# A change to a kernel

A Trainium2 kernel in raw Bass. Each change is traced through the code before it is run; then its result is given, and at the end why.

## The inputs

From the reference program:

~~~python
kernel_name = 'mk_gps_d1_gnn_r32_a7fd4b'
~~~

The reference program's inputs, by name, type and shape:

~~~text
x: float32 [10000, 512]
src: int32 [10000]
dst: int32 [10000]
L0_gnn_label: int32 [1]
L0_gnn_W1_l: float32 [512, 512]
L0_gnn_W1_r: float32 [512, 512]
L0_gnn_b1: float32 [512]
L0_gnn_W2_l: float32 [512, 512]
L0_gnn_W2_r: float32 [512, 512]
L0_gnn_b2: float32 [512]
L0_mix_w_qkv: float32 [512, 1536]
L0_mix_proj_mat: float32 [8, 64, 64]
L0_mix_w_proj: float32 [512, 512]
L0_mix_b_proj: float32 [512]
L0_ffn_Wr: float32 [512, 8]
L0_ffn_br: float32 [8]
L0_ffn_W1: float32 [8, 512, 64]
L0_ffn_b1: float32 [8, 64]
L0_ffn_W2: float32 [8, 64, 512]
L0_ffn_b2: float32 [8, 512]
~~~

## The kernel

This version passes the check below. Parts that the changes do not touch are left out, as marked.

~~~python
from contextlib import ExitStack
import concourse.bass as bass
from concourse import mybir
P = 128
D = 512
KC = D // P
TG = 4
GROUP = TG * P
N = 10000
NG = 4 * -(-N // (4 * GROUP))
NP = NG * GROUP
NT = NG * TG
PAIRS = NG // 2
TRASH = NP - P
HEADS, HD = 8, 64
EXP, EH = 8, 64
SLOTS = 21
AW = 520
LOW = 32
STACK = LOW + EXP
# ... lines 21 to 27 stand in the diff
ACT = mybir.ActivationFunctionType
F32 = mybir.dt.float32
F32R = mybir.dt.float32r
I32 = mybir.dt.int32
U32 = mybir.dt.uint32
def need(eng, sem, value):
    if not (isinstance(value, int) and value <= 0):
        eng.wait_ge(sem, value)
def active(t, lag, count):
    return not isinstance(t, int) or 0 <= t - lag < count
def turns(eng, body, tail, head=1, last=0, skip=0):
    for k in range(skip, 8 * head):
        body(k // 8, k % 8)
    with eng.Fori(head, PAIRS - last) as it:
        for k in range(8):
            body(it, k)
    for k in range(8 * last):
        body(PAIRS - last + k // 8, k % 8)
    for k in range(tail):
        body(PAIRS, k)
def group_turns(eng, body, tail, head=1, last=0):
# ... lines 49 to 57 left out
def quad_turns(eng, body, tail, last=0):
# ... lines 59 to 77 left out
def build(nc, x, src, dst, w1lT, w1rT, b1, w2lT, w2rT, b2, wqT, wkT, wv, pmat, wproj, bproj,
          wr, br, f1, fb1, f2, fb2, ident_in, tri_in, bmask_in, hmask_in, trash_in, expand_in,
          consts_in, pad_in, out):
    with ExitStack() as ctx:
        def sb(name, shape, dt=F32):
            return ctx.enter_context(nc.sbuf_tensor(name, shape, dt))
        def sem(name):
            return ctx.enter_context(nc.semaphore(name))
        def split_d(name, shape):
            return [nc.dram_tensor(f"{name}_{n}_d", shape, F32) for n in ("high", "low")]
# ... lines 88 to 92 left out
        agg2_d = nc.dram_tensor("agg2_d", [NP, D], F32)
        y_d = nc.dram_tensor("y_d", [NP, D], F32)
        part_d = nc.dram_tensor("part_d", [NG, P, TG * D], F32)
        b2_d = nc.dram_tensor("b2_d", [2, EXP * D], F32)
        xs_d = nc.dram_tensor("xs_d", [EXP * REG, AW], F32)
        agg1_g = agg1_d.ap().rearrange("(g p j) w -> g p (j w)", p=P, j=TG)
        agg2_g = agg2_d.ap().rearrange("(g p j) w -> g p (j w)", p=P, j=TG)
# ... lines 100 to 104 left out
        bank = [ctx.enter_context(nc.psum_tensor(f"bank{i}", [P, D], F32)) for i in range(8)]
        ident = sb("ident", [P, P])
# ... lines 107 to 111 left out
        bias = sb("bias", [P, D])
# ... lines 113 to 117 left out
        def at(name, first, count=1, dt=F32, shape=None):
            return nc.alloc_sbuf_tensor_at(name, shape or [P, count, TG, D], dt,
                                           offset=base + int(first * TG * D * 4))
        def halves(name, first, count=1):
# ... lines 122 to 140 left out
        mqz, mx_ = halves("qz", 5, 2), at("m_x", 10, 2)
        phq = [at("phi_q0", 18), at("phi_q1", 4)]
        w1s = at("W1_split", 19, dt=F32R, shape=[P, EXP, KC, 2, EH])
        W1x = at("W1x", 0, dt=F32R, shape=[P, EXP * KC * P + 3 * P])
        W2a, W2b = at("W2_twice", 16, dt=F32R, shape=[P, EXP, D]), at("W2_low_b2", 19, dt=F32R, shape=[P, EXP, D])
        rp = [at(f"r_part{i}", s, shape=[P, TG, D]) for i, s in enumerate((18, 10, 11, 14))]
        ra = [at(f"r_agg{i}", s, shape=[P, TG, D]) for i, s in enumerate((4, 2, 3, 15))]
        rows = at("r_rows", 5, shape=[P, 4, TG, AW])
        rxn, rxT = at("r_xn", 13, shape=[P, 2, D]), at("r_xnT", 13.5, shape=[P, 2, KC, P])
        b2raw, b2s = at("b2_raw", 13, shape=[P, D]), at("b2_halves", 13.25, dt=F32R, shape=[P, D])
# ... lines 151 to 162 stand in the diff
        cn, nt = word("r_count", 1472, [EXP], I32), word("r_tiles_i", 1480, [EXP], I32)
        ntf, until, jump = (word(f"r_{n}", 1488 + 8 * i, [EXP]) for i, n in enumerate(("tiles", "until", "jump")))
        place = word("r_place_i", 1512, [4, TG, 1], I32)
        xh = word("x_relu", 1536, [2, 2, P], F32R)
        past, gone = at("x_past", 13, shape=[P, EXP - 1, XT]), at("x_gone", 13.3125, shape=[P, EXP - 1, XT])
        tabf = at("x_table_f", 13.625, shape=[P, 2, XT])
        tabE, tabS = (at(f"x_table{i}", 13.75 + 0.0625 * i, dt=I32, shape=[P, XT]) for i in range(2))
        xs, xo = at("x_rows", 5, shape=[P, 16, AW]), at("x_out", 10, shape=[P, 4, D])
        xn = at("x_xn", 2.25, shape=[P, 2, D])
        xT_ = [at("x_xnT_high", 2.75, dt=F32R, shape=[P, 2, KC, P]), at("x_xnT_low", 3.25, dt=F32R, shape=[P, 2, KC, P])]
# ... lines 173 to 221 left out
        a_phi, a_ph, a_pl = sem("key_phi"), sem("key_phi_high"), sem("key_phi_low")
        a_T, a_ks = sem("key_outer_summed"), sem("key_summed")
# ... lines 224 to 232 stand in the diff
        b_tr, b_ev, b_al = sem("hid_transposed"), sem("hid_aggT"), sem("hid_aggT_low")
        b_h, b_hs, b_th = sem("hid_h"), sem("hid_h_sum"), sem("hid_tanh")
        b_hh, b_hl = sem("hid_h_high"), sem("hid_h_low")
        b_y, b_yo = sem("hid_y"), sem("hid_y_out")
        m_ph, m_ht, m_x, m_st = (pair(n) for n in ("mix_phi_in", "mix_hT_in", "mix_x_in", "mix_stored"))
# ... lines 238 to 240 left out
        m_p, m_po = sem("mix_product"), sem("mix_part")
        r_in = [sem(f"r_part_and_agg_in{k}") for k in range(4)]
# ... lines 243 to 249 stand in the diff
        x_sc = [sem(f"x_scattered{k}") for k in range(4)]
        x_xn, x_tr, x_ev, x_lo = sem("x_xn"), sem("x_transposed"), sem("x_xnT_high"), sem("x_xnT_low")
# ... lines 252 to 260 left out
        def need_apart(eng, sem, value):
            need(eng, sem, value)
            if not isinstance(value, int):
                eng.sem_inc(s_past[eng.engine], 1)
# ... lines 265 to 270 left out
        def kpn(w):
            return w.rearrange("(c p) n -> p c n", p=P)
        LAG = ({"gather": 2, "stats": 4, "norm": 5, "build": 5, "high": 5, "sum": 6, "scatter": 7},
# ... lines 274 to 280 stand in the diff
        def edge_steps(turn, k):
            t = 8 * turn + k
            if isinstance(t, int) and t < 32:
# ... lines 284 to 292 left out
        def edge_load(sp, ph, turn, b):
# ... lines 294 to 296 left out
            for to, of in ((esrc[:, b, :], src_g[g]), (edst[:, b, :], dst_g[g]),
                           (erow[:, b, :], dst_row[g].to_broadcast([P, GROUP]))):
                sp.dma_start(to, of).then_inc(e_in[b], 16)
# ... lines 300 to 306 left out
        def edge_gather(pool, ph, turn, k, table, skip=0):
# ... lines 308 to 310 left out
        def edge_scatter(pool, ph, turn, k, agg, width):
            it = item(ph, turn, k, "scatter")
            if it:
# ... lines 314 to 318 left out
                pool.indirect_dma_start(agg, bass.IndirectOffsetOnAxis(ap=eidx[:, j, 0:1], axis=0),
                                        O[:, j, 0:width], None, compute_op=ALU.add).then_inc(e_sc, 16)
        def edge_build(dve, ph, turn, k):
# ... lines 322 to 326 left out
            if j == 0:
                dve.wait_ge(e_in[b], 48 * (ph * PAIRS + turn1 + 1))
# ... lines 329 to 335 left out
            dve.scalar_tensor_tensor(Sj[:, :], row, dstf[:, b, j:j + 1], tri[:, :], ALU.is_equal,
                                     ALU.mult, accum_out=cnt[:, j:j + 1]).then_inc(e_cnt, 1)
# ... lines 338 to 344 left out
            dve.scalar_tensor_tensor(eidx[:, j, :], cnt1[:, j:j + 1], todump[:, b, j:j + 1],
                                     dstf[:, b, j:j + 1], ALU.mult, ALU.add).then_inc(e_s, 1)
# ... lines 347 to 392 left out
        def _(sp):
            for to, of in ((wkTs[:, 0], kpn(wkT)), (wqTs[:, 0], kpn(wqT))):
                sp.dma_start(to, of).then_inc(s_wk, 16)
# ... lines 396 to 402 left out
            for to, of in consts:
                sp.dma_start(to, of).then_inc(s_w, 16)
            for o in (0, LOW):
                sp.dma_start(low[o:o + HEADS, 0, :], expand_in.rearrange("e c p -> e (c p)")).then_inc(s_w, 16)
            sp.dma_start(raw[:, 0], kpn(splits[0][0])).then_inc(s_raw, 16)
# ... lines 408 to 412 left out
            for to, of in late:
                sp.dma_start(to, of).then_inc(s_late, 16)
            sp.wait_ge(s_prep, 5)
            def nodes(turn, k):
# ... lines 417 to 432 left out
                if active(g, 0, NG) and j == 3:
                    sp.dma_start(agg2_g[g].rearrange("p (q w) -> p q w", w=D),
                                 zs[:, None, :].bitcast(F32).to_broadcast([P, TG, D])).then_inc(s_z2, 16)
                if isinstance(t, int) and t in split_end:
# ... lines 437 to 443 left out
                    if i + 1 < len(splits):
                        sp.dma_start(raw[:, 0], kpn(splits[i + 1][0])).then_inc(s_raw, 16)
                    else:
                        sp.dma_start(wvs[:, 0], kpn(wv)).then_inc(s_fw, 16)
                if isinstance(t, int) and t == NT - 2:
                    sp.wait_ge(a_tr, NT - TG)
                    sp.wait_ge(a_xl, NT - TG)
                    sp.dma_start(wps[:, 0], kpn(wproj)).then_inc(s_fw, 16)
# ... lines 452 to 469 left out
            def hidden(turn, b):
                g = 2 * turn + b
                end = isinstance(g, int) and g == NG
# ... lines 473 to 487 left out
                if isinstance(g, int) and g == 2:
                    sp.wait_ge(c_ml, KC)
# ... lines 490 to 494 left out
            for b in range(2):
                sp.wait_ge(b_yst[b], 16 * PAIRS)
# ... lines 497 to 499 left out
            for to, of in ((cst[:, :], consts_in),
                           (b2raw[0:EXP, :], fb2), (b2raw[LOW:STACK, :], fb2)):
                sp.dma_start(to, of).then_inc(s_craw, 16)
            def w2_in(to, twice, odd, of):
                sp.dma_start(to[HD * twice:HD * twice + HD, odd:EXP:2, :].bitcast(F32),
                             of.ap()[HD * odd:HD * odd + HD].rearrange("h (c n) -> h c n", c=KC)).then_inc(s_f, 16)
            def mix(turn, k):
                b, j = k // 4, k % 4
                g = 2 * turn + b
                known = isinstance(g, int)
                if active(g, 1, NG) and j == 0 and not (known and g < 3):
                    turn1, b1_ = lagged(turn, b, 1, 2)
                    sp.wait_ge(m_p, 4 * (g - 2))
                    sp.dma_start(flat(hT, b1_), hT_d[g - 1]).then_inc(m_ht[b1_], 16)
                if j == 1:
                    if active(g, 3, NG):
                        sp.wait_ge(m_po, 4 * (g - 2))
                        sp.dma_start(part_d[g - 3], flat(mx_, 1 - b)).then_inc(m_st[1 - b], 16)
                    if active(g, 1, NG) and not (known and g < 3):
                        turn1, b1_ = lagged(turn, b, 1, 2)
                        sp.wait_ge(m_st[b1_], 16 * turn1)
                        sp.dma_start(flat(mx_, b1_), x_g[g - 1]).then_inc(m_x[b1_], 16)
                if active(g, -1, NG) and j == 2 and not (known and g < 1):
                    turn1, b1_ = lagged(turn, b, -1, 2)
                    sp.wait_ge(m_qz, 4 * g)
                    sp.dma_start(flat(phq[b1_]), q_d[2 * turn1 + b1_]).then_inc(m_ph[b1_], 16)
                for turn_e, ke in edge_steps(turn, k):
                    if ke % 4 == 2:
                        turn1, b1_ = lagged(turn_e, ke // 4, -1, 2)
                        g1 = 2 * turn1 + b1_
                        if active(g1, 0, NG) and not (isinstance(g1, int) and g1 < 2):
# ... lines 531 to 537 stand in the diff
                    sp.wait_ge(s_b2, 3)
                    for n in range(2):
                        sp.dma_start(b2_d.ap()[n:n + 1].rearrange("a (e n) -> (a e) n", e=EXP),
                                     b2s[LOW * n:LOW * n + EXP, :].bitcast(F32)).then_inc(s_craw, 16)
                if known and g == 6 and j == 3:
                    sp.wait_ge(s_craw, 16 * 8)
                    for n in range(2):
                        sp.dma_start(W2b[HD + n:HD + n + 1, :, :].rearrange("p e n -> p (e n)").bitcast(F32),
# ... lines 546 to 569 stand in the diff
                                     f1_d[n][:]).then_inc(s_f, 16)
                if isinstance(g, int) and g == 16:
                    for twice in range(2):
                        for odd in range(2):
                            w2_in(W2a, twice, odd, f2_d[0])
            quad_turns(sp, route, 0, last=1)
# ... lines 576 to 582 stand in the diff
            sp.wait_ge(r_tb, TB)
            def expert(turn, k):
                s = 16 * turn + k
                if active(s, 0, XT):
                    need(sp, x_xn, s - 5)
                    row = sp.value_load(tabS[0:1, bass.ds(s, 1)], min_val=0, max_val=EXP * REG - P)
                    sp.dma_start(xs[:, k, :], xs_d[bass.ds(row, P), :]).then_inc(x_in[k % 8], 16)
# ... lines 590 to 593 left out
        def _(pool):
# ... lines 595 to 609 left out
            def nodes(turn, k):
# ... lines 611 to 620 left out
                if active(t, 2, NT):
                    turn2, k2 = lagged(turn, k, 2)
# ... lines 623 to 626 left out
                if active(t, 4, NT):
                    rows = 128 if not (isinstance(t, int) and t - 4 >= NT - TG) else (N - (NP - GROUP)) // TG
# ... lines 629 to 634 left out
                if isinstance(t, int) and t in quarter:
                    split(*quarter[t])
            turns(pool, nodes, 7, head=5)
            pool.wait_ge(e_sc, 16 * NT)
            for b in range(2):
                pool.wait_ge(b_yst[b], 16 * PAIRS)
            pool.wait_ge(s_z2, 16 * NG)
            def mix(turn, k):
                t = 8 * turn + k
                for te in edge_steps(turn, k):
# ... lines 645 to 651 stand in the diff
                if active(g, 3, NG):
                    k3 = (k - 3) % 4
                    need_apart(pool, r_ch, CH * (g - 2))
                    for j in range(TG):
                        pool.indirect_dma_start(xs_d.ap(), bass.IndirectOffsetOnAxis(ap=place[:, k3, j, 0:1], axis=0),
                                                rows[:, k3, j, :], None).then_inc(r_sc[k3], 16)
                if active(g, 0, NG):
                    need_apart(pool, r_x2, 13 * (g + 1))
                    pool.tensor_scalar(veps[:, :], rows[:, k, :, D + 1], EPS, None, ALU.add)
                    pool.tensor_scalar(rows[:, k, :, D + 2], rows[:, k, :, D], -1.0, None, ALU.mult).then_inc(r_v, 1)
                    pool.wait_ge(r_v, 3 * g + 1)
                    pool.tensor_tensor(rows[:, k, :, D + 1], veps[:, :], nhalf[:, :], ALU.pow).then_inc(r_v, 1)
# ... lines 664 to 676 left out
        def _(act):
# ... lines 678 to 685 left out
            def nodes(turn, k):
# ... lines 687 to 691 left out
                if active(t, 2, NT):
                    turn2, k2 = lagged(turn, k, 2)
                    act.wait_ge(a_xn, t - 1)
                    need(act, a_T, t - 5)
                    act.copy(axr[0][:, 0, k2 % 4, :], ax[:, k2 // 4, k2 % 4, :]).then_inc(a_xh, 1)
# ... lines 697 to 714 left out
                if active(t, 2, NT):
                    turn2, k2 = lagged(turn, k, 2)
# ... lines 717 to 738 left out
            turns(act, nodes, 7, head=5)
            act.wait_ge(a_T, NT)
            for i in range(KC // 2, KC):
                act.copy(K2T[:, 0, i, :], bank[i][:, :]).then_inc(c_k2, 1)
# ... lines 743 to 749 stand in the diff
            for j in range(4):
                act.wait_ge(a_qr[j], 32 * NG)
            act.wait_ge(c_ml, KC)
# ... lines 753 to 779 left out
            def mix(turn, k):
                t = 8 * turn + k
                edges = edge_steps(turn, k)
                if active(t, 1, NT) and k % 4 == 1:
                    g = 2 * turn + k // 4
                    act.wait_ge(m_z, g + 1)
                    need(act, m_zb, 4 * g)
                    act.copy(zs[0:STACK, :], pd[0:STACK, :]).then_inc(m_zh, 1)
                for te in edges[0:1]:
                    edge_high(act, 1, *te)
                if active(t, 3, NT):
                    turn3, kk = lagged(turn, k, 3)
                    act.wait_ge(m_qz, t - 2)
                    need(act, m_p, 4 * (2 * turn3 + kk // 4 - 1))
                    act.copy(mqz[0][:, kk // 4, kk % 4, :], low[:, kk % 4, :]).then_inc(m_qh, 1)
                if active(t, 4, NT):
                    turn4, kk = lagged(turn, k, 4)
                    if kk % 4 == 0:
                        act.wait_ge(m_ht[kk // 4], 16 * (turn4 + 1))
                    act.copy(mhT[0][:, kk // 4, kk % 4, :], hT[:, kk // 4, kk % 4, :]).then_inc(m_hh, 1)
                for te in edges[0:1]:
                    edge_out(act, 1, *te, bank[7][:, :])
                for te in edges[1:]:
                    edge_high(act, 1, *te)
                    edge_out(act, 1, *te, bank[7][:, :])
                if isinstance(t, int) and t == 16:
                    act.wait_ge(s_craw, 16 * 3)
                    act.copy(b2s[LOW:STACK, :], b2raw[LOW:STACK, :]).then_inc(s_b2, 1)
                    act.copy(b2s[0:EXP, :], b2raw[0:EXP, :]).then_inc(s_b2, 1)
            act.wait_ge(b_yst[1], 16 * (PAIRS - 1))
            for j, steps in enumerate(((0, 1), (2, 3), (4,), ())):
# ... lines 811 to 817 stand in the diff
                    i = 4 * (g - 1) + j
                    if j == 0:
                        act.wait_ge(r_v, 3 * g)
                    need(act, r_tr, i - 1)
                    act.activation(rxn[:, j % 2, :], rows[:, k1, j, 0:D], ACT.Identity,
                                   bias=rows[:, k1, j, D + 2:D + 3], scale=rows[:, k1, j, D + 1:D + 2]
                                   ).then_inc(r_xn, 1)
                def turned(j):
                    i = 4 * (g - 1) + j
                    act.wait_ge(r_tr, i + 1)
                    need(act, r_l, i - 1)
                    act.copy(rxT[:, j % 2, :, :], chunks(bank[j % 2])).then_inc(r_ev, 1)
                if active(g, 1, NG):
                    normal(0)
# ... lines 832 to 838 stand in the diff
                    turned(1)
# ... lines 840 to 845 stand in the diff
                if active(s, 2, XT):
                    act.wait_ge(x_tr, s - 1)
                    need(act, x_h, s - 3)
                    act.copy(xT_[0][:, b, :, :], chunks(bank[b])).then_inc(x_ev, 1)
                if active(s, 6, XT):
# ... lines 851 to 853 left out
                    act.activation(xh[0:EH, b, 1, :], bank[4 + b][0:EH, 0:P], ACT.Relu).then_inc(x_r, 1)
# ... lines 855 to 861 left out
        def _(dve):
# ... lines 863 to 870 left out
            def nodes(turn, k):
# ... lines 872 to 898 left out
                if active(t, 1, NT):
# ... lines 900 to 903 left out
                    dve.tensor_scalar(xr, xr, mv[:, s1, 0:1], rs[:, s1:s1 + 1],
                                      ALU.subtract, ALU.mult).then_inc(a_xn, 1)
# ... lines 906 to 912 left out
                if active(t, 6, NT):
                    qr = qbuf[:, 0, (k - 6) % 4, :]
                    dve.wait_ge(a_qexp, 2 * (t - 5))
                    dve.scalar_tensor_tensor(qr, bank[6][:, :], 0.0, qr, ALU.max, ALU.add).then_inc(a_qphi, 1)
                if active(t, 3, NT):
                    lo = low[:, (k - 3) % 4, :]
                    dve.wait_ge(a_exp, 2 * (t - 2))
                    dve.scalar_tensor_tensor(lo, bank[7][:, :], 0.0, lo, ALU.max, ALU.add).then_inc(a_phi, 1)
                if active(t, 2, NT):
                    turn2, k2 = lagged(turn, k, 2)
                    cols = slice(k2 % 4 * P, (k2 % 4 + 1) * P)
                    dve.wait_ge(a_ev, t - 1)
                    low_half(dve, xT[1][:, k2 // 4, :, cols], chunks(bank[5]), xT[0][:, k2 // 4, :, cols]
                             ).then_inc(a_tl, 1)
            turns(dve, nodes, 6, head=5)
            dve.wait_ge(a_T, NT)
            for i in range(KC // 2):
                dve.tensor_copy(K2T[:, 0, i, :], bank[i][:, :]).then_inc(c_k2, 1)
            dve.wait_ge(c_ks, 1)
            dve.tensor_copy(ksum[:, :], bank[4][:, 2 * P:2 * P + 2 * KC:2]).then_inc(c_ks, 1)
            dve.wait_ge(s_late, 16 * len(late))
# ... lines 934 to 940 stand in the diff
            ins.then_inc(c_ks, 1)
# ... lines 942 to 948 stand in the diff
                         ).then_inc(c_ml, 1)
            def mean(turn, b):
# ... lines 951 to 957 left out
                dve.tensor_copy(rdeg[:, bass.ds(4 * g, TG)], rd[:, b, :])
                for j in range(TG):
                    dve.tensor_scalar(agg[:, j, 0:D], agg[:, j, 0:D], rd[:, b, j:j + 1], None,
                                      ALU.mult).then_inc(b_ag, 1)
# ... lines 962 to 987 left out
            def mix(turn, k):
                t = 8 * turn + k
                if active(t, 1, NT) and k % 4 == 1:
                    g = 2 * turn + k // 4
                    dve.wait_ge(m_zh, g + 1)
                    low_half(dve, zs[LOW:STACK, :], pd[LOW:STACK, :], zs[LOW:STACK, :]).then_inc(m_zl, 1)
                if active(t, 3, NT):
                    turn3, kk = lagged(turn, k, 3)
                    dve.wait_ge(m_zb, t - 2)
                    dve.tensor_tensor(low[:, kk % 4, :], phq[kk // 4][:, 0, kk % 4, :], bank[kk % 2][:, :],
                                      ALU.mult).then_inc(m_qz, 1)
                for te in edge_steps(turn, k):
                    edge_build(dve, 1, *te)
                if active(t, 9, NT):
                    turn9, kk = lagged(turn, k, 9)
                    xr = mx_[:, kk // 4, kk % 4, :]
                    if kk % 4 == 0:
                        dve.wait_ge(m_x[kk // 4], 16 * (turn9 + 1))
                    dve.wait_ge(m_p, t - 8)
                    dve.tensor_tensor(xr, bank[4 + kk % 2][:, :], xr, ALU.add).then_inc(m_po, 1)
                if active(t, 4, NT):
                    turn4, kk = lagged(turn, k, 4)
                    dve.wait_ge(m_qh, t - 3)
                    low_half(dve, mqz[1][:, kk // 4, kk % 4, :], low[:, kk % 4, :],
                             mqz[0][:, kk // 4, kk % 4, :]).then_inc(m_ql, 1)
                    dve.wait_ge(m_hh, t - 3)
                    low_half(dve, mhT[1][:, kk // 4, kk % 4, :], hT[:, kk // 4, kk % 4, :],
                             mhT[0][:, kk // 4, kk % 4, :]).then_inc(m_hl, 1)
                if active(t, 0, NT) and k % 4 == 0:
                    g = 2 * turn + k // 4
                    dve.wait_ge(m_den, g + 1)
                    need(dve, m_zl, g)
                    dve.reciprocal(pd[0:STACK, :], bank[2][0:STACK, :]).then_inc(m_z, 1)
# ... lines 1021 to 1027 stand in the diff
            dve.tensor_copy(before[:, :], cst[:, 0:P])
            dve.tensor_copy(allp[:, :], cst[:, P:2 * P])
            dve.tensor_copy(xh[HD:P, :, 1, :], cst[HD:P, None, P:2 * P].to_broadcast([HD, 2, P]))
            def over(small):
                return small[:, :, None].to_broadcast([P, TG, EXP])
            def each(row):
                return row[:, None, :].to_broadcast([P, TG, EXP])
            def route(turn, k):
                g, k2 = 4 * turn + k, (k - 2) % 4
                n = CH * (g - 2)
                def x2(j):
# ... lines 1039 to 1042 left out
                    if j == 0:
                        dve.tensor_copy(rd[:, k % 2, :], rdeg[:, bass.ds(4 * g, TG)]).then_inc(r_x2, 1)
                        need(dve, r_sc[k], 64 * turn)
                        dve.wait_ge(r_in[k], 32 * (turn + 1))
                        dve.wait_ge(r_x2, 13 * g + 1)
                    dve.scalar_tensor_tensor(row, ra[k][:, j, :], rd[:, k % 2, j:j + 1], rp[k][:, j, :],
                                             ALU.mult, ALU.add).then_inc(r_x2, 1)
                    dve.wait_ge(r_x2, i + 1)
                    dve.bn_stats(st[:, :], row).then_inc(r_x2, 1)
# ... lines 1052 to 1087 stand in the diff
                if active(g, 2, NG):
                    best()
# ... lines 1090 to 1098 left out
            dve.wait_ge(r_ch, CH * NG)
# ... lines 1100 to 1114 left out
            made(15, dve.tensor_reduce(tabf[one, 0, :], past[one, :, :].rearrange("p e u -> p u e"),
                                       axis=mybir.AxisListType.X, op=ALU.add))
            made(16, dve.tensor_reduce(tabf[one, 1, :], gone[one, :, :].rearrange("p e u -> p u e"),
                                       axis=mybir.AxisListType.X, op=ALU.add))
# ... lines 1119 to 1122 left out
            def expert(turn, k):
                s, b = 16 * turn + k, k % 2
                if active(s, 8, XT):
# ... lines 1126 to 1132 left out
                    dve.scalar_tensor_tensor(xo[:, k % 4, :], bank[6 + b][:, :], xs[:, k8, D + 3:D + 4],
                                             xs[:, k8, 0:D], ALU.mult, ALU.add).then_inc(x_o, 1)
                if active(s, 4, XT):
# ... lines 1136 to 1143 left out
                    dve.tensor_tensor(xhs[:, b, :].rearrange("p (a h) -> p a h", a=2),
                                      bank[2 + b][:, None, 0:EH].to_broadcast([P, 2, EH]),
                                      xt1[:, b, None, :].to_broadcast([P, 2, EH]), ALU.add).then_inc(x_hs, 1)
# ... lines 1147 to 1156 left out
        def _(pe):
# ... lines 1158 to 1179 left out
            def nodes(turn, k):
# ... lines 1181 to 1200 left out
                if active(t, 2, NT):
                    turn2, k2 = lagged(turn, k, 2)
# ... lines 1203 to 1205 left out
                    turn_tile(bank[5], ax[:, k2 // 4, k2 % 4, :]).then_inc(a_tr, 1)
# ... lines 1207 to 1212 left out
                if active(t, 5, NT):
# ... lines 1214 to 1216 left out
                    first = isinstance(t, int) and t == 5
# ... lines 1218 to 1230 left out
            last.then_inc(c_ks, 1)
            pe.wait_ge(c_k2, KC)
            pe.wait_ge(c_ks, 2)
# ... lines 1234 to 1237 left out
            for c in range(KC):
                for i in range(KC):
                    last = pe.matmul(bank[4 + c][:, 0:P], wvs[:, 0, i, c * P:(c + 1) * P],
# ... lines 1241 to 1247 stand in the diff
            pe.wait_ge(c_ks, 3)
            pe.wait_ge(s_split, 4 * len(splits))
# ... lines 1250 to 1283 left out
            def spread(turn, k):
                t = 8 * turn + k
                if active(t, 2, NT):
                    turn2, k2 = lagged(turn, k, 2)
                    if k2 % 4 == 0:
                        pe.wait_ge(m_zl, 2 * turn2 + k2 // 4 + 1)
# ... lines 1290 to 1306 left out
            def mix(turn, k):
                t, b, j = 8 * turn + k, k // 4, k % 4
                late = isinstance(t, int) and t == 8
                if active(t, 0, NT) and j == 0 and not late:
                    denominators(turn, b)
                spread(turn, k)
                edges = edge_steps(turn, k)
                for te in edges[0:1]:
                    edge_pe(pe, 1, *te, bank[7][:, :])
                if active(t, 8, NT):
                    turn8, kk = lagged(turn, k, 8)
                    b8, j8 = kk // 4, kk % 4
                    if j8 == 0:
                        pe.wait_ge(m_hl, t - 8 + 4)
                        pe.wait_ge(m_ql, t - 8 + 4)
                    need(pe, m_po, t - 9)
                    pp, cols = bank[4 + j8 % 2][:, :], slice(j8 * P, (j8 + 1) * P)
                    product(pp, lambda n, c: mhT[n][:, b8, c, cols], lambda n, c: W2r[n][:, 0, c, :],
                            stop=False)
                    product(pp, lambda n, c: mqz[n][:, b8, c, cols], lambda n, c: M[n][:, 0, c, :],
                            start=False).then_inc(m_p, 1)
                if late:
# ... lines 1329 to 1335 stand in the diff
            def route(turn, k):
                g = 4 * turn + k
                def logits(j):
# ... lines 1339 to 1366 stand in the diff
                    logits(0)
                    turn_row(2)
# ... lines 1369 to 1378 left out
            def expert(turn, k):
# ... lines 1380 to 1403 left out
                if active(s, 5, XT):
                    pe.wait_ge(x_hs, 2 * (s - 4))
                    need(pe, x_rl, s - 6)
                    pe.transpose(bank[5 - b][:, 0:P], xhs[:, 1 - b, :], ident[:, :]).then_inc(x_ht, 1)
# ... lines 1408 to 1412 left out
def kernel(x, src, dst, L0_gnn_label, L0_gnn_W1_l, L0_gnn_W1_r, L0_gnn_b1, L0_gnn_W2_l, L0_gnn_W2_r,
# ... lines 1414 to 1418 left out
    def lay(a):
        return np.ascontiguousarray(a)
# ... lines 1421 to 1425 left out
    dstp = (TRASH + np.arange(NP) // TG % P).astype(np.int32)
    dstp[:N] = dst
    qkv = np.asarray(L0_mix_w_qkv)
    assert NP - N <= GROUP and N % TG == 0
    consts = np.zeros((P, CW), np.float32)
    consts[:, 0:P] = p[:, None] < p[None, :]
    consts[:, P:2 * P] = 1.0
    consts[:, 296:304] = EXP - np.arange(EXP)
    consts[:, 304:312] = np.arange(EXP) * REG
# ... lines 1435 to 1442 stand in the diff
        "b1": lay(np.asarray(L0_gnn_b1).reshape(KC, P).T),
        "w2lT": lay(np.asarray(L0_gnn_W2_l).T), "w2rT": lay(np.asarray(L0_gnn_W2_r).T),
        "b2": lay(L0_gnn_b2).reshape(1, D),
# ... lines 1446 to 1452 stand in the diff
        "ident_in": np.eye(P, dtype=np.float32),
        "tri_in": (p[None, :] < p[:, None]).astype(np.float32),
        "bmask_in": (p[None, :] // HD == p[:, None] // HD).astype(np.float32),
        "hmask_in": (np.arange(STACK)[None, None, :] % HEADS == (np.arange(KC)[None, :, None] * P
                                                                 + p[:, None, None]) // HD).astype(np.float32),
        "trash_in": (TRASH + p[:, None]).astype(np.float32),
        "expand_in": (np.arange(EXP * EH).reshape(1, KC, P) // EH
                      == np.arange(EXP)[:, None, None]).astype(np.float32),
        "consts_in": consts, "pad_in": pads,
# ... lines 1462 to 1472 left out
~~~

## The check

Each version is built for the chip and then run in the instruction-level simulator with its race detector on. The run must end, and the outputs must be finite and agree with the reference within bounds. A version can fail by a data race, a semaphore race, a deadlock, NaN or inf, wrong values, a read of memory that it has not written, or a refusal by the build. The simulator fills memory that was never written with NaN and refuses most reads of bytes that still belong to an earlier tile. The race detector takes semaphore waits and drains, with what follows from them, as order. Queue order serves between TensorE's matmuls and transposes, except in the row-tile case below; on another engine it does not order a compute instruction's write after an earlier compute instruction's read, whatever the distance. It also counts as data races, when nothing orders them, two engines on one PSUM bank and 32-partition quadrant, reads included; two matmuls from different row tiles of one tiling mode into one bank and quadrant; and two Pool instructions in which different Q7 cores both read or both write the same 16 partitions, the cores being counted from each operand's start partition. A wait on an engine's compute instruction covers its earlier compute instructions. Most reads of SBUF or PSUM bytes last written under another tensor's name are refused, padding included.

## Change 1, to the kernel above

~~~diff
--- before.py
+++ after.py
@@ -21,7 +21,7 @@
 EPS = 1e-5
 REG = NP + 2 * P
 XT = NT + EXP
-CH = 14
+CH = 13
 CW = 1120
 TB = 19
 ALU = mybir.AluOpType
@@ -151,12 +151,14 @@
         def word(name, first, shape, dt=F32):
             return nc.alloc_sbuf_tensor_at(name, [P] + shape, dt, offset=base + (12 * TG * D + first) * 4)
         cst = word("moe_constants", 0, [CW])
-        wrs, b1s = word("wr", 256, [KC, EXP]), word("b1_rows", 312, [EXP, EH])
-        brs, rev, first = word("br", 288, [EXP]), cst[:, 296:304], cst[:, 304:312]
+        wrs = word("wr", 256, [KC, EXP])
+        b1s = word("b1_rows", 312, [EXP, EH])
+        brc, rev, first = word("br", 288, [1]), cst[:, 296:304], cst[:, 304:312]
         order, idn = cst[:, 824:824 + XT], cst[:, 1040:1040 + NT]
         before, allp = word("r_before", 1120, [P], F32R), word("r_all", 912, [P], F32R)
-        lg, eq, sc, onehot, pos = (word(f"r_{n}", 1248 + 32 * i, [TG, EXP], F32R if i == 3 else F32) for i, n in
-                                   enumerate(("logit", "equal", "score", "onehot", "place")))
+        eq, sc, onehot, pos = (word(f"r_{n}", 1280 + 32 * i, [TG, EXP], F32R if i == 2 else F32) for i, n in
+                               enumerate(("equal", "score", "onehot", "place")))
+        lgT = at("r_logitsT", 9.125, shape=[P, 2, GROUP])
         mx, td, te, rt, m2, pf = (word(f"r_{n}", 1408 + 8 * i, [TG]) for i, n in
                                   enumerate(("max", "top", "top_exp", "top_r", "best", "place_f")))
         run, runi = word("r_run", 1456, [EXP]), word("r_run_i", 1464, [EXP], I32)
@@ -224,9 +226,9 @@
         a_qp, a_qexp, a_qphi = sem("query_product"), sem("query_min_exp"), sem("query_phi")
         a_rp, a_re = sem("root_product"), sem("root_out")
         a_qr = [sem(f"query_root_stored{i}") for i in range(4)]
-        c_ks, c_k2 = sem("fold_key_sums"), sem("fold_k2")
-        c_kv, c_kvc = sem("fold_kv"), sem("fold_kv_kept")
-        c_m, c_mb, c_mh, c_ml = sem("fold_m"), sem("fold_m_bias"), sem("fold_m_high"), sem("fold_m_low")
+        c_ks, c_k2 = sem("fold_key_sums_and_m_bias"), sem("fold_k2_and_kv_kept")
+        c_kv = sem("fold_kv")
+        c_m, c_mh, c_ml = sem("fold_m"), sem("fold_m_high"), sem("fold_m_low")
         b_agg, b_rin, b_yst = pair("hid_agg_in"), pair("hid_root_in"), pair("hid_y_stored")
         b_hst = sem("hid_h_stored")
         b_d, b_ag = sem("hid_degree"), sem("hid_mean")
@@ -243,7 +245,8 @@
         r_sc = [sem(f"r_scattered{k}") for k in range(4)]
         r_x2 = sem("r_rdegree_x2_stats")
         r_v = sem("r_scales")
-        r_xn, r_tr, r_ev, r_l = sem("r_xn"), sem("r_transposed"), sem("r_xnT"), sem("r_logits")
+        r_xn, r_tr, r_ev, r_l = sem("r_xn"), sem("r_transposed"), sem("r_xnT"), sem("r_logitsT")
+        r_lt, r_l2 = sem("r_logitsT_kept"), sem("r_logits")
         r_ch, r_e, r_rk = sem("r_choice"), sem("r_top_exp"), sem("r_ranked")
         r_tb, r_pad = sem("x_table"), sem("x_pads")
         x_in = [sem(f"x_rows_in{k}") for k in range(8)]
@@ -274,7 +277,7 @@
                {"gather": 0, "build": 2, "high": 2, "sum": 3, "scatter": 4})
         mix_edges, done = [], 0
         for t in range(32):
-            now = 0 if t < 6 else 1
+            now = 0 if t < 6 else 1 + (t in (12, 20, 28))
             mix_edges.append([(s // 8, s % 8) for s in range(done, done + now)])
             done += now
         ahead = done - 32
@@ -531,7 +534,7 @@
                             edge_load(sp, 1, turn1, b1_)
                 if known and g == 3 and j == 3:
                     sp.wait_ge(s_craw, 16 * 3)
-                    for to, of in ((wrs[:, :, :], kpn(wr)), (brs[:, :], br.to_broadcast([P, EXP])),
+                    for to, of in ((wrs[:, :, :], kpn(wr)), (brc[0:EXP, :], br),
                                    (b1s[:, :, :].rearrange("p e h -> p (e h)"), fb1.to_broadcast([P, EXP * EH]))):
                         sp.dma_start(to, of).then_inc(s_craw, 16)
                 if known and g == 5 and j == 3:
@@ -546,24 +549,30 @@
                                      b2_d.ap()[n:n + 1]).then_inc(s_f, 16)
                         w2_in(W2b, 0, n, f2_d[1])
             turns(sp, mix, 5, head=4, last=1)
+            def part_in(g, k):
+                sp.dma_start(rp[k][:, :, :].rearrange("p j n -> p (j n)"), part_d[g]).then_inc(r_in[k], 16)
+            def agg_in(g, k):
+                sp.dma_start(ra[k][:, :, :].rearrange("p j n -> p (j n)"), agg2_g[g]).then_inc(r_in[k], 16)
             sp.wait_ge(m_st[0], 16 * (PAIRS - 1))
             sp.wait_ge(m_qz, NT)
-            sp.dma_start(rp[0][:, :, :].rearrange("p j n -> p (j n)"), part_d[0]).then_inc(r_in[0], 16)
+            part_in(0, 0)
+            mix(PAIRS, 5)
+            mix(PAIRS + 1, 1)
+            sp.wait_ge(m_p, NT)
+            part_in(3, 3)
+            sp.wait_ge(m_st[0], 16 * PAIRS)
+            part_in(1, 1)
+            sp.wait_ge(m_st[1], 16 * PAIRS)
+            part_in(2, 2)
             sp.wait_ge(e_sc, 16 * 2 * NT)
-            sp.dma_start(ra[0][:, :, :].rearrange("p j n -> p (j n)"), agg2_g[0]).then_inc(r_in[0], 16)
-            mix(PAIRS, 5)
-            sp.wait_ge(m_p, NT)
-            sp.dma_start(ra[1][:, :, :].rearrange("p j n -> p (j n)"), agg2_g[1]).then_inc(r_in[1], 16)
-            mix(PAIRS + 1, 1)
-            sp.wait_ge(m_st[0], 16 * PAIRS)
-            sp.dma_start(rp[1][:, :, :].rearrange("p j n -> p (j n)"), part_d[1]).then_inc(r_in[1], 16)
-            sp.wait_ge(m_st[1], 16 * PAIRS)
+            for k in range(4):
+                agg_in(k, k)
             def route(turn, k):
                 g = 4 * turn + k
-                if active(g, 0, NG) and not (isinstance(g, int) and g < 2):
+                if active(g, 0, NG) and not (isinstance(g, int) and g < 4):
                     need(sp, r_x2, 13 * (g - 3) - 2)
-                    sp.dma_start(rp[k][:, :, :].rearrange("p j n -> p (j n)"), part_d[g]).then_inc(r_in[k], 16)
-                    sp.dma_start(ra[k][:, :, :].rearrange("p j n -> p (j n)"), agg2_g[g]).then_inc(r_in[k], 16)
+                    part_in(g, k)
+                    agg_in(g, k)
                 if isinstance(g, int) and g == 3:
                     for n in range(2):
                         sp.dma_start(W1x[:, TG * D * n:TG * D * (n + 1)].bitcast(F32),
@@ -576,7 +585,7 @@
             sp.wait_ge(r_tb, 1)
             for e in range(EXP):
                 end = sp.value_load(runi[0:1, e:e + 1], min_val=0, max_val=EXP * REG - P)
-                sp.dma_start(xs_d[bass.ds(end, P), :], pad_in).then_inc(r_pad, 16)
+                sp.dma_start(xs_d[bass.ds(end, P), D:AW], pad_in).then_inc(r_pad, 16)
             for k in range(4):
                 sp.wait_ge(r_sc[k], 16 * NT // 4)
             sp.wait_ge(r_pad, 16 * EXP)
@@ -645,7 +654,7 @@
                     edge_low(pool, 1, *te)
                     edge_gather(pool, 1, *te, y_d.ap())
                     edge_scatter(pool, 1, *te, agg2_d.ap(), D)
-            turns(pool, mix, 11, head=4, last=1)
+            turns(pool, mix, 8, head=4, last=1)
             pool.wait_ge(e_sc, 16 * 2 * NT)
             def route(turn, k):
                 g = 4 * turn + k
@@ -743,7 +752,7 @@
             for c in range(KC):
                 act.wait_ge(c_m, c + 1)
                 if c == 0:
-                    act.wait_ge(c_mb, 1)
+                    act.wait_ge(c_ks, 4)
                 act.copy(M[0][:, 0, c, :], m0 if c == 0 else bank[c][:, :]).then_inc(c_mh, 1)
             act.wait_ge(s_late, 16 * len(late))
             act.wait_ge(s_z2, 16 * NG)
@@ -811,7 +820,7 @@
                 y_out(PAIRS - 1, 1, j)
                 for k in steps:
                     mix(0, k)
-            turns(act, mix, 11, head=4, last=1, skip=5)
+            turns(act, mix, 8, head=4, last=1, skip=5)
             def route(turn, k):
                 g, k1 = 4 * turn + k, (k - 1) % 4
                 def normal(j):
@@ -832,7 +841,7 @@
                     normal(1)
                     turned(0)
                 if active(g, 2, NG):
-                    act.wait_ge(r_ch, CH * (g - 2) + 3)
+                    act.wait_ge(r_ch, CH * (g - 2) + 2)
                     act.activation(te[:, :], td[:, :], ACT.Exp).then_inc(r_e, 1)
                 if active(g, 1, NG):
                     normal(2)
@@ -840,6 +849,10 @@
                     normal(3)
                     turned(2)
                     turned(3)
+                    act.wait_ge(r_l, 4 * g)
+                    need(act, r_l2, g - 2)
+                    act.activation(lgT[0:EXP, 1 - k % 2, :], bank[3 - k % 2][0:EXP, :], ACT.Identity,
+                                   bias=brc[0:EXP, 0:1]).then_inc(r_lt, 1)
             quad_turns(act, route, 2)
             def expert(turn, k):
                 s, b = 16 * turn + k, k % 2
@@ -934,7 +947,7 @@
             for c in range(KC):
                 dve.wait_ge(c_kv, c + 1)
                 dve.tensor_tensor(kvT[:, c, :], bank[4 + c][:, 0:P], bmask[:, :], ALU.mult
-                                  ).then_inc(c_kvc, 1)
+                                  ).then_inc(c_k2, 1)
             dve.wait_ge(c_ks, 2)
             for c in range(KC):
                 ins = dve.tensor_scalar(KS[:, c, :], KS[:, c, :], ksum[:, c:c + 1], None, ALU.mult)
@@ -942,7 +955,7 @@
             dve.wait_ge(c_ks, 3)
             dve.wait_ge(c_m, 1)
             dve.scalar_tensor_tensor(m0, bias[:, :], KS[:, 0, 0:1], bank[0][:, :], ALU.mult, ALU.add
-                                     ).then_inc(c_mb, 1)
+                                     ).then_inc(c_ks, 1)
             for c in range(KC):
                 dve.wait_ge(c_mh, c + 1)
                 low_half(dve, M[1][:, 0, c, :], m0 if c == 0 else bank[c][:, :], M[0][:, 0, c, :]
@@ -1021,7 +1034,7 @@
                 if isinstance(t, int) and t == 17:
                     dve.wait_ge(s_b2, 1)
                     low_half(dve, b2s[LOW:STACK, :], b2raw[LOW:STACK, :], b2s[LOW:STACK, :]).then_inc(s_b2, 1)
-            turns(dve, mix, 11, head=4, last=1)
+            turns(dve, mix, 9, head=4, last=1)
             dve.wait_ge(s_craw, 16 * 8)
             dve.tensor_copy(run[:, :], first)
             dve.memset(rows[:, :, :, D:AW], 0.0)
@@ -1052,36 +1065,34 @@
                     need_apart(dve, r_x2, i + 2)
                     dve.bn_aggr(rows[:, k, j, D:D + 2], st[:, :]).then_inc(r_x2, 1)
                 def best():
-                    dve.wait_ge(r_l, 4 * (g - 1))
-                    dve.tensor_tensor(lg[:, :, :], bank[2 + 4 * (k % 2)][:, 0:TG * EXP].rearrange(
-                        "p (j e) -> p j e", j=TG), each(brs), ALU.add).then_inc(r_ch, 1)
+                    logit = bank[4 + k % 2][:, 0:TG * EXP].rearrange("p (j e) -> p j e", j=TG)
+                    dve.wait_ge(r_l2, g - 1)
+                    dve.tensor_reduce(mx[:, :], logit, axis=mybir.AxisListType.X, op=ALU.max).then_inc(r_ch, 1)
                     dve.wait_ge(r_ch, n + 1)
-                    dve.tensor_reduce(mx[:, :], lg[:, :, :], axis=mybir.AxisListType.X, op=ALU.max).then_inc(r_ch, 1)
-                    dve.wait_ge(r_ch, n + 2)
                     dve.tensor_tensor(td[:, :], mx[:, :], mx[:, :], ALU.subtract).then_inc(r_ch, 1)
-                    dve.tensor_tensor(eq[:, :, :], lg[:, :, :], over(mx), ALU.is_equal).then_inc(r_ch, 1)
+                    dve.tensor_tensor(eq[:, :, :], logit, over(mx), ALU.is_equal).then_inc(r_ch, 1)
+                    dve.wait_ge(r_ch, n + 3)
+                    dve.tensor_tensor(sc[:, :, :], eq[:, :, :], each(rev), ALU.mult).then_inc(r_ch, 1)
                     dve.wait_ge(r_ch, n + 4)
-                    dve.tensor_tensor(sc[:, :, :], eq[:, :, :], each(rev), ALU.mult).then_inc(r_ch, 1)
+                    dve.tensor_reduce(m2[:, :], sc[:, :, :], axis=mybir.AxisListType.X, op=ALU.max).then_inc(r_ch, 1)
                     dve.wait_ge(r_ch, n + 5)
-                    dve.tensor_reduce(m2[:, :], sc[:, :, :], axis=mybir.AxisListType.X, op=ALU.max).then_inc(r_ch, 1)
-                    dve.wait_ge(r_ch, n + 6)
                     dve.tensor_tensor(onehot[:, :, :], over(m2), each(rev), ALU.is_equal).then_inc(r_ch, 1)
                 def places():
                     dve.tensor_copy(rows[:, k2, :, D + 4], idn[:, bass.ds(4 * (g - 2), TG)])
                     dve.wait_ge(r_rk, g - 1)
-                    dve.tensor_tensor(pos[:, :, :], bank[3][:, 0:TG * EXP].rearrange("p (j e) -> p j e", j=TG),
+                    dve.tensor_tensor(pos[:, :, :], bank[6][:, 0:TG * EXP].rearrange("p (j e) -> p j e", j=TG),
                                       each(run), ALU.add).then_inc(r_ch, 1)
                     dve.wait_ge(r_e, g - 1)
                     dve.reciprocal(rt[:, :], te[:, :]).then_inc(r_ch, 1)
-                    dve.wait_ge(r_ch, n + 8)
+                    dve.wait_ge(r_ch, n + 7)
                     dve.tensor_tensor(pos[:, :, :], pos[:, :, :], onehot[:, :, :].bitcast(F32), ALU.mult
                                       ).then_inc(r_ch, 1)
+                    dve.wait_ge(r_ch, n + 8)
+                    dve.tensor_tensor(rows[:, k2, :, D + 3], te[:, :], rt[:, :], ALU.mult).then_inc(r_ch, 1)
                     dve.wait_ge(r_ch, n + 9)
-                    dve.tensor_tensor(rows[:, k2, :, D + 3], te[:, :], rt[:, :], ALU.mult).then_inc(r_ch, 1)
-                    dve.wait_ge(r_ch, n + 10)
                     dve.tensor_reduce(pf[:, :], pos[:, :, :], axis=mybir.AxisListType.X, op=ALU.add).then_inc(r_ch, 1)
-                    dve.tensor_tensor(run[:, :], run[:, :], bank[3][:, 64:64 + EXP], ALU.add).then_inc(r_ch, 1)
-                    dve.wait_ge(r_ch, n + 12)
+                    dve.tensor_tensor(run[:, :], run[:, :], bank[6][:, 64:64 + EXP], ALU.add).then_inc(r_ch, 1)
+                    dve.wait_ge(r_ch, n + 11)
                     dve.tensor_copy(place[:, k2, :, 0], pf[:, :]).then_inc(r_ch, 1)
                 x2(0)
                 x2(1)
@@ -1241,7 +1252,7 @@
                                      K2T[:, 0, i, c * P:(c + 1) * P], start=i == 0, stop=i == KC - 1)
                 last.then_inc(c_kv, 1)
             for c in range(KC):
-                pe.wait_ge(c_kvc, c + 1)
+                pe.wait_ge(c_k2, KC + c + 1)
                 pe.matmul(bank[c][:, :], kvT[:, c, :], wps[:, 0, c, :], start=True, stop=True
                           ).then_inc(c_m, 1)
             pe.wait_ge(c_ml, KC)
@@ -1329,7 +1340,7 @@
                     denominators(turn, b)
                 for te in edges[1:]:
                     edge_pe(pe, 1, *te, bank[7][:, :])
-            turns(pe, mix, 11, head=4, last=1, skip=6)
+            turns(pe, mix, 8, head=4, last=1, skip=6)
             pe.wait_ge(s_craw, 16 * 8)
             pe.wait_ge(m_qz, NT)
             pe.wait_ge(m_z, NG)
@@ -1339,28 +1350,36 @@
                     i = 4 * (g - 1) + j
                     pe.wait_ge(r_ev, i + 1)
                     if j == 0:
-                        need(pe, r_ch, CH * (g - 3) + 1)
-                    col = EXP * j
+                        need(pe, r_lt, g - 2)
                     for c in range(KC):
-                        last = pe.matmul(bank[2 + 4 * ((k - 1) % 2)][:, col:col + EXP], rxT[:, j % 2, c, :], wrs[:, c, :],
+                        last = pe.matmul(bank[3 - k % 2][0:EXP, j * P:(j + 1) * P], wrs[:, c, :], rxT[:, j % 2, c, :],
                                          start=c == 0, stop=c == KC - 1)
                     last.then_inc(r_l, 1)
+                def turn_logits():
+                    need_apart(pe, r_lt, g - 1)
+                    need_apart(pe, r_ch, CH * (g - 4) + 3)
+                    for j in range(TG):
+                        last = pe.transpose(bank[4 + k % 2][:, EXP * j:EXP * (j + 1)],
+                                            lgT[0:EXP, k % 2, j * P:(j + 1) * P], ident[0:EXP, 0:EXP])
+                    last.then_inc(r_l2, 1)
                 def turn_row(j):
                     i = 4 * (g - 1) + j
                     pe.wait_ge(r_xn, i + 1)
                     need(pe, r_ev, i - 1)
                     turn_tile(bank[j % 2], rxn[:, j % 2, :]).then_inc(r_tr, 1)
                 def rank():
-                    pe.wait_ge(r_ch, CH * (g - 2) + 7)
+                    pe.wait_ge(r_ch, CH * (g - 2) + 6)
                     chosen = onehot[:, :, :].rearrange("p j e -> p (j e)")
-                    pe.matmul(bank[3][:, 0:TG * EXP], before[:, :], chosen, start=True, stop=False)
+                    pe.matmul(bank[6][:, 0:TG * EXP], before[:, :], chosen, start=True, stop=False)
                     for j in range(1, TG):
-                        pe.matmul(bank[3][:, EXP * j:TG * EXP], allp[:, :], chosen[:, 0:EXP * (TG - j)],
+                        pe.matmul(bank[6][:, EXP * j:TG * EXP], allp[:, :], chosen[:, 0:EXP * (TG - j)],
                                   start=False, stop=j == TG - 1)
                     for j in range(TG):
-                        last = pe.matmul(bank[3][:, 64:64 + EXP], allp[:, :], onehot[:, j, :],
+                        last = pe.matmul(bank[6][:, 64:64 + EXP], allp[:, :], onehot[:, j, :],
                                          start=j == 0, stop=j == TG - 1)
                     last.then_inc(r_rk, 1)
+                if active(g, 2, NG):
+                    turn_logits()
                 if active(g, 1, NG):
                     turn_row(0)
                     turn_row(1)
@@ -1435,8 +1454,8 @@
     consts[:, 824:824 + XT] = np.arange(XT)
     t = np.arange(NT)
     consts[:, 1040:1040 + NT] = ((t // TG * GROUP + t % TG)[None, :] + TG * p[:, None])
-    pads = np.zeros((P, AW), np.float32)
-    pads[:, D + 4], pads[:, D + 5] = NP + p, P
+    pads = np.zeros((P, AW - D), np.float32)
+    pads[:, 4], pads[:, 5] = NP + p, P
     arrays = {
         "x": xp, "src": srcp, "dst": dstp,
         "w1lT": lay(np.asarray(L0_gnn_W1_l).T), "w1rT": lay(np.asarray(L0_gnn_W1_r).T),
@@ -1446,7 +1465,7 @@
         "wqT": lay(qkv[:, 0:D].T), "wkT": lay(qkv[:, D:2 * D].T), "wv": lay(qkv[:, 2 * D:3 * D]),
         "pmat": lay(L0_mix_proj_mat), "wproj": lay(L0_mix_w_proj),
         "bproj": lay(L0_mix_b_proj).reshape(1, D),
-        "wr": lay(L0_ffn_Wr), "br": lay(L0_ffn_br).reshape(1, EXP),
+        "wr": lay(L0_ffn_Wr), "br": lay(L0_ffn_br).reshape(EXP, 1),
         "f1": lay(np.asarray(L0_ffn_W1).transpose(1, 0, 2)).reshape(D, EXP * EH),
         "fb1": lay(L0_ffn_b1).reshape(1, EXP * EH),
         "f2": lay(L0_ffn_W2).reshape(EXP * EH, D), "fb2": lay(L0_ffn_b2),
~~~

### Trace

1. The hunks, in order.
- `CH` goes from 14 to 13.
- `brs` becomes `brc` ([1], word 288). `lg` goes and `lgT` appears at unit 9.125. `eq`, `sc`, `onehot`, `pos` stay in place.
- `c_kvc` merges into `c_k2` and `c_mb` into `c_ks`. `r_lt` and `r_l2` are new.
- `mix_edges` takes two edges at t = 12, 20, 28.
- SP loads `brc[0:EXP, :]`, and the first four part/agg loads are reordered.
- The pad store narrows to `xs_d[bass.ds(end, P), D:AW]`, and `pads` to [P, 8].
- Mix tails become 8 on Pool, ACT and PE, and 9 on DVE.
- ACT waits for `+ 2` before Exp and copies logits to `lgT` from bank 2 or 3.
- DVE `best`/`places` read banks 4/5 and bank 6.
- PE logits are transposed in role, `turn_logits` is new, and `rank` moves to bank 6.
- `br` is (EXP, 1).

2. Does `CH` match? `best` increments mx 1, td 2, eq 3, sc 4, m2 5, onehot 6. `places` gives pos 7, rt 8, pos product 9, D+3 10, pf 11, run 12, place 13. The waits n+1, n+3, n+4, n+5, n+7, n+8, n+9 and n+11 each name the producer of the next operand. Exp waits +2 (td) and rank +6 (onehot). These close.

3. Merged semaphores. `c_ks` counts PE 1, ksum 2, KS 3, m0 4, and ACT waits 4. `c_k2` reaches 4 from two ACT and two DVE copies. Could a kvT increment stand in for an ACT one? kvT waits `c_kv`, which PE raises only after `pe.wait_ge(c_k2, KC)`. Closed by that line.

4. Edge schedule. N = 10000 gives NG = 20, NT = 80, PAIRS = 10. The first 32 steps now take 26 + 3 = 29 edges, so `ahead` = -3. The last scatter (item 79, lag 4) falls in edge step 83, at t = 86. A tail of 8 reaches 87. DVE's `active(t, 9, NT)` needs t = 88, which a tail of 9 reaches; PE's lag 8 needs 87. Second edges are taken by `edges[1:]` on ACT and PE and by loops on SP, DVE and Pool. The bodies of edge_pe and edge_high are left out, so their buffer distances cannot be followed.

5. SP reorder. `part_in(0,0)` follows `m_qz` NT, which frees `phq[0]` (unit 18). `mix(PAIRS, 5)` and `mix(PAIRS + 1, 1)` store parts 18 and 19. rp[1] and rp[2] (units 10, 11, the old `mx_`) follow the full `m_st` waits, and the agg loads follow `e_sc` 2·NT. rp[3] at unit 14 follows `m_p` NT; what held unit 14 is left out. Each `r_in[k]` receives 32 for its first group, as DVE's `32 * (turn + 1)` asks, and the route loop starts at g = 4. No fault in the printed part.

6. Router handshakes at g. Logits of group g-1 go to bank 3-k%2 after `r_lt` g-2, when group g-3 has left that bank. ACT waits `r_l` 4g, and `r_l2` g-2 frees the `lgT` slot 1-k%2 that group g-3 used. PE at g reads slot k%2 for group g-2 after `r_lt` g-1, and writes bank 4+k%2 after `CH * (g - 4) + 3`, the eq of group g-4. DVE waits `r_l2` g-1. For g = 2 the r_ch wait vanishes. Is the mix read of bank 4 then ordered? `r_lt` depends on `r_xn`, then `r_v`, then DVE's `r_x2`, and a wait on DVE covers its earlier instructions. Ordered.

7. Bank 6: the next `rank` waits for the next group's +6, after the previous group's run and place. The transposes have K = 8 at row tile 0 and nothing in them accumulates. DVE takes one PSUM tensor per instruction, which the Trainium skill's PSUM page demands. `lgT` covers 9.125 to 9.625; `rows` ends at 9.0625. Only partitions 0-7 are written and read. `brc` is loaded under `s_craw`; ACT does not wait for it at 128, but `r_l` comes from PE after `pe.wait_ge(s_craw, 16 * 8)`. Closed.

8. The pad store. Who writes xs_d columns 0 to D of the pad rows now? The scatters write whole 520-column rows, but only for real places: one row per token, 10240 in all. Pad rows, the 128 after each expert's last token, formerly took 520 zero-based columns from `pad_in`. Now only columns 512 to 519 are written. `xs_d` is a fresh DRAM tensor, and no printed line fills it otherwise; some lines of Pool's opening are left out.

9. Are those columns read? `sp.dma_start(xs[:, k, :], xs_d[bass.ds(row, P), :])` still loads all 520 columns of 128 rows. There are XT = 88 tiles for 10240 tokens, that is 80 full tiles' worth. An expert whose count is not a multiple of 128 ends in a partly filled tile, so pad rows are read; and if all counts were multiples, eight spare tiles would still have to point somewhere. Bytes of `xs_d` never written hold the NaN fill.

10. Does masking stop the NaN? The pad scales D+1, D+2 and D+3 are 0, but NaN·0 + 0 is NaN in a normalised row. DVE's `scalar_tensor_tensor(xo..., bank[6 + b], xs[..D + 3], xs[:, k8, 0:D], MULT, ADD)` also adds the unwritten columns directly, so `xo` pad rows are NaN whatever the matmul gives. The pad index NP + p may keep those rows out of the final output, yet the NaN arises on the way, and if the transpose acts as an identity product it would spread to real tokens of the tile.

11. Weighing: the counts, banks and router handshakes close. The unwritten pad columns are met on every schedule, at the expert stage, and before that no fault is shown. The tile load is a DMA that reads never-written DRAM, which holds NaN fill, and a compute instruction then produces NaN. The forecast is NaN on the way, with a report as an unwritten read as the alternative. The remaining doubt is a left-out line that fills `xs_d`.

Verdict before the run: it produces NaN or inf (chance of passing: 15 in 100).

### Result

The version produced NaN or inf.

~~~text
NonfiniteError: xs_d has 28672 nan elements, 43.07692307692308%
~~~

## Trying a fix

Steps 8 and 9 found it: the tile load reads P × AW = 66560 elements of `xs_d`, and 28672 is 56 pad rows × D = 512, the columns that `D:AW` omits. Nothing printed writes them; the pad store must span all 520, with `pads` as wide.

~~~diff
--- before.py
+++ after.py
@@ -586,5 +586,5 @@
             for e in range(EXP):
                 end = sp.value_load(runi[0:1, e:e + 1], min_val=0, max_val=EXP * REG - P)
-                sp.dma_start(xs_d[bass.ds(end, P), D:AW], pad_in).then_inc(r_pad, 16)
+                sp.dma_start(xs_d[bass.ds(end, P), :], pad_in).then_inc(r_pad, 16)
             for k in range(4):
                 sp.wait_ge(r_sc[k], 16 * NT // 4)
@@ -1455,6 +1455,6 @@
     t = np.arange(NT)
     consts[:, 1040:1040 + NT] = ((t // TG * GROUP + t % TG)[None, :] + TG * p[:, None])
-    pads = np.zeros((P, AW - D), np.float32)
-    pads[:, 4], pads[:, 5] = NP + p, P
+    pads = np.zeros((P, AW), np.float32)
+    pads[:, D + 4], pads[:, D + 5] = NP + p, P
     arrays = {
         "x": xp, "src": srcp, "dst": dstp,
~~~

Each pad store again writes 128 whole rows, zero in columns 0 to 511, with `NP + p` and `P` in D + 4 and D + 5, so every tile load meets written bytes. `r_pad` still receives 16 for each of 8 stores, and no SBUF space changes. The failing read came after the router, so its banks and waits have largely run. A race reported later, or a fault in the expert stage, is the remaining risk, and a modest one. Chance of passing: 88 in 100.

The patched version passed the check.

The run confirms that whole pad rows in `xs_d` end the unwritten read, and no second fault showed in the check; the patched version was not run on a chip. The patch cures the fault and adds no wait. It gives up the narrowed pad store, a small part of the change, and keeps the router, semaphore and schedule parts. The two hunks depend on each other's width and were not tested alone.

## Why change 1 failed

The rule comes from the task's check: memory never written holds NaN, and a load that reads it fails the run, whether or not its rows are later discarded. Before the change, a full-width `pad_in` store defined every column of the padding rows. What those columns would hold on a chip, and whether it could reach a real token through the transposes, was not run.

The trace in hindsight. Steps 8 and 9 decided it, and they hold. Step 11 is false in one place: "a compute instruction then produces NaN" is not how the failure was met; the message reports the NaN in `xs_d` itself, so no computed result was needed. Step 10's spread to real tokens stays untested. Step 8's doubt about a left-out line that fills `xs_d` is settled: none covered all of these columns. Steps 4 and 5 left edge buffers and unit 14 to unseen lines; the patched version passed with them unchanged.

To carry over. When a store that pads a DRAM buffer is narrowed to some columns, check each later load's width against it: rows written only by that store are undefined in the dropped columns, even if their results are meant to be discarded.
